# Round trip of the output projection's low weight parts through a DRAM scratch tensor during layer 0, with the counts on the table semaphore

A Trainium2 kernel in raw Bass, reviewed for correctness before it was run.

## The reference

~~~python
import numpy as np
import jax
import jax.numpy as jnp
def _softmax(x, axis=-1):
    return jax.nn.softmax(x, axis=axis)
def _gelu(x):
    return jax.nn.gelu(x, approximate=True)
def _silu(x):
    return jax.nn.silu(x)
def _sigmoid(x):
    return jax.nn.sigmoid(x)
def _layernorm(x, axis=-1, eps=1e-05):
    m = jnp.mean(x, axis=axis, keepdims=True)
    v = jnp.var(x, axis=axis, keepdims=True)
    return (x - m) / jnp.sqrt(v + eps)
def _scatter_add(tgt, idx, src, axis=0):
    return tgt.at[idx].add(src)
def _segment_sum(src, seg, n):
    return jax.ops.segment_sum(src, seg, n)
kernel_name = 'mk_cond_resid_d2_seqx_r2_de2641'
def setup_inputs(seed: int=0):
    np.random.seed(seed)
    _w = jnp.asarray
    def _rec_inputs():
        import jax
        import jax.numpy as jnp
        _rk = jax.random.key(seed)
        x = -0.0002928 + 1 * jax.random.normal(jax.random.fold_in(_rk, 1), (32, 128, 512), jnp.float32)
        _lenS = 128 - jax.random.randint(jax.random.fold_in(_rk, 7), (32,), 0, max(1, 128 // 4) + 1, jnp.int32)
        _lenS2 = 128 - jax.random.randint(jax.random.fold_in(_rk, 8), (32,), 0, max(1, 128 // 4) + 1, jnp.int32)
        fside_16xSxS_0 = -5.72187e-05 + 0.999849 * jax.random.normal(jax.random.fold_in(_rk, 11), (16, 128, 128), jnp.float32)
        cond_64 = -0.0265395 + 0.99382 * jax.random.normal(jax.random.fold_in(_rk, 13), (32, 64), jnp.float32)
        _validS = jnp.arange(128)[None, :] < _lenS[:, None]
        _validS2 = jnp.arange(128)[None, :] < _lenS2[:, None]
        _causal = jnp.tril(jnp.ones((128, 128), dtype=bool))
        mask_BxS_bk0 = jnp.logical_not(jnp.broadcast_to(_validS[:, :], (32, 128)))
        mask_BxS_bf1 = jnp.ones((32, 128), dtype=bool)
        return (x, fside_16xSxS_0, cond_64, mask_BxS_bk0, mask_BxS_bf1)
    x, fside_16xSxS_0, cond_64, mask_BxS_bk0, mask_BxS_bf1 = _rec_inputs()
    def _L0_cond_setup():
        import jax, jax.numpy as jnp
        import numpy as np
        B, N, DIM, H, DH = (2, 1024, 512, 16, 64)
        INNER = H * DH
        EPS = 1e-05
        def layernorm(x, g):
            mean = jnp.mean(x, axis=-1, keepdims=True)
            var = jnp.var(x, axis=-1, keepdims=True)
            return (x - mean) * jax.lax.rsqrt(var + EPS) * g
        key = jax.random.key(seed)
        ks = jax.random.split(key, 10)
        x = jax.random.normal(ks[0], (B, N, DIM), dtype=jnp.float32)
        attn_bias = jax.random.normal(ks[1], (H, N, N), dtype=jnp.float32)
        mask = jax.random.randint(ks[2], (B, N), 0, 2).astype(bool)
        g_in = jnp.ones((DIM,), dtype=jnp.float32)
        null_attn_bias = jax.random.normal(ks[3], (H,), dtype=jnp.float32)
        null_kv = jax.random.normal(ks[4], (2, DH), dtype=jnp.float32)
        Wq = jax.random.normal(ks[5], (DIM, INNER), dtype=jnp.float32) * 0.02
        Wkv = jax.random.normal(ks[6], (DIM, 2 * DH), dtype=jnp.float32) * 0.02
        Wo = jax.random.normal(ks[7], (INNER, DIM), dtype=jnp.float32) * 0.02
        g_out = jnp.ones((DIM,), dtype=jnp.float32)
        return {'x': x, 'attn_bias': attn_bias, 'mask': mask, 'g_in': g_in, 'null_attn_bias': null_attn_bias, 'null_kv': null_kv, 'Wq': Wq, 'Wkv': Wkv, 'Wo': Wo, 'g_out': g_out}
    _L0_cond_all = _L0_cond_setup()
    _L0_cond_in = {k: v for k, v in _L0_cond_all.items() if k in ('g_in', 'null_attn_bias', 'Wq', 'Wkv', 'Wo', 'g_out')}
    del _L0_cond_all
    def _L1_cond_setup():
        import jax, jax.numpy as jnp
        import numpy as np
        DIM = 512
        HEADS = 16
        DIM_HEAD = 64
        SCALE = 8.0
        def ln(x, g, eps=1e-05):
            mean = x.mean(axis=-1, keepdims=True)
            var = ((x - mean) ** 2).mean(axis=-1, keepdims=True)
            return (x - mean) * jax.lax.rsqrt(var + eps) * g
        def l2norm(t):
            n = jnp.maximum(jnp.linalg.norm(t, axis=-1, keepdims=True), 1e-12)
            return t / n
        def rel_pos_bias(n, w0, b0, g0, w1, b1, g1, w2, b2, dtype):
            pos = jnp.arange(-n + 1, n, dtype=dtype)[:, None]
            h = jax.nn.silu(ln(pos @ w0 + b0, g0))
            h = jax.nn.silu(ln(h @ w1 + b1, g1))
            h = h @ w2 + b2
            i = jnp.arange(n)
            idx = i[:, None] - i[None, :] + n - 1
            bias = h[idx]
            return jnp.transpose(bias, (2, 0, 1))
        key = jax.random.key(seed)
        ks = jax.random.split(key, 16)
        b, n = (2, 1024)
        inner = HEADS * DIM_HEAD
        s = 0.02
        return {'x': jax.random.normal(ks[0], (b, n, DIM), jnp.float32), 'mask': jnp.ones((b, n), dtype=bool), 'g_norm': jnp.ones((DIM,), jnp.float32), 'Wq': jax.random.normal(ks[1], (DIM, inner), jnp.float32) * s, 'Wkv': jax.random.normal(ks[2], (DIM, 2 * DIM_HEAD), jnp.float32) * s, 'q_scale': jnp.ones((DIM_HEAD,), jnp.float32), 'k_scale': jnp.ones((DIM_HEAD,), jnp.float32), 'null_kv': jax.random.normal(ks[3], (2, DIM_HEAD), jnp.float32), 'null_attn_bias': jax.random.normal(ks[4], (HEADS,), jnp.float32), 'w0': jax.random.normal(ks[5], (1, DIM), jnp.float32) * s, 'b0': jnp.zeros((DIM,), jnp.float32), 'g0': jnp.ones((DIM,), jnp.float32), 'w1': jax.random.normal(ks[6], (DIM, DIM), jnp.float32) * s, 'b1': jnp.zeros((DIM,), jnp.float32), 'g1': jnp.ones((DIM,), jnp.float32), 'w2': jax.random.normal(ks[7], (DIM, HEADS), jnp.float32) * s, 'b2': jnp.zeros((HEADS,), jnp.float32), 'Wout': jax.random.normal(ks[8], (inner, DIM), jnp.float32) * s, 'g_out': jnp.ones((DIM,), jnp.float32)}
    _L1_cond_all = _L1_cond_setup()
    _L1_cond_in = {k: v for k, v in _L1_cond_all.items() if k in ('g_norm', 'Wq', 'Wkv', 'q_scale', 'k_scale', 'null_attn_bias', 'w0', 'b0', 'g0', 'w1', 'b1', 'g1', 'w2', 'b2', 'Wout', 'g_out')}
    del _L1_cond_all
    return {'x': x, 'fside_16xSxS_0': fside_16xSxS_0, 'cond_64': cond_64, 'mask_BxS_bk0': mask_BxS_bk0, 'mask_BxS_bf1': mask_BxS_bf1, 'L0_cond_g_in': _L0_cond_in['g_in'], 'L0_cond_null_attn_bias': _L0_cond_in['null_attn_bias'], 'L0_cond_Wq': _L0_cond_in['Wq'], 'L0_cond_Wkv': _L0_cond_in['Wkv'], 'L0_cond_Wo': _L0_cond_in['Wo'], 'L0_cond_g_out': _L0_cond_in['g_out'], 'L1_cond_g_norm': _L1_cond_in['g_norm'], 'L1_cond_Wq': _L1_cond_in['Wq'], 'L1_cond_Wkv': _L1_cond_in['Wkv'], 'L1_cond_q_scale': _L1_cond_in['q_scale'], 'L1_cond_k_scale': _L1_cond_in['k_scale'], 'L1_cond_null_attn_bias': _L1_cond_in['null_attn_bias'], 'L1_cond_w0': _L1_cond_in['w0'], 'L1_cond_b0': _L1_cond_in['b0'], 'L1_cond_g0': _L1_cond_in['g0'], 'L1_cond_w1': _L1_cond_in['w1'], 'L1_cond_b1': _L1_cond_in['b1'], 'L1_cond_g1': _L1_cond_in['g1'], 'L1_cond_w2': _L1_cond_in['w2'], 'L1_cond_b2': _L1_cond_in['b2'], 'L1_cond_Wout': _L1_cond_in['Wout'], 'L1_cond_g_out': _L1_cond_in['g_out']}
def reference(x, fside_16xSxS_0, cond_64, mask_BxS_bk0, mask_BxS_bf1, L0_cond_g_in, L0_cond_null_attn_bias, L0_cond_Wq, L0_cond_Wkv, L0_cond_Wo, L0_cond_g_out, L1_cond_g_norm, L1_cond_Wq, L1_cond_Wkv, L1_cond_q_scale, L1_cond_k_scale, L1_cond_null_attn_bias, L1_cond_w0, L1_cond_b0, L1_cond_g0, L1_cond_w1, L1_cond_b1, L1_cond_g1, L1_cond_w2, L1_cond_b2, L1_cond_Wout, L1_cond_g_out):
    import jax
    import jax.numpy as jnp
    def _L0_cond_ref(x, attn_bias, mask, g_in, null_attn_bias, null_kv, Wq, Wkv, Wo, g_out):
        import jax, jax.numpy as jnp
        import numpy as np
        B, N, DIM, H, DH = (2, 1024, 512, 16, 64)
        INNER = H * DH
        EPS = 1e-05
        def layernorm(x, g):
            mean = jnp.mean(x, axis=-1, keepdims=True)
            var = jnp.var(x, axis=-1, keepdims=True)
            return (x - mean) * jax.lax.rsqrt(var + EPS) * g
        b, n, _ = x.shape
        scale = DH ** (-0.5)
        xn = layernorm(x, g_in)
        q = (xn @ Wq).reshape(b, n, H, DH).transpose(0, 2, 1, 3) * scale
        kv = xn @ Wkv
        k, v = (kv[..., :DH], kv[..., DH:])
        nk = jnp.broadcast_to(null_kv[0], (b, 1, DH))
        nv = jnp.broadcast_to(null_kv[1], (b, 1, DH))
        k = jnp.concatenate([nk, k], axis=1)
        v = jnp.concatenate([nv, v], axis=1)
        sim = jnp.einsum('bhid,bjd->bhij', q, k)
        null_col = jnp.broadcast_to(null_attn_bias[:, None, None], (H, n, 1))
        bias = jnp.concatenate([null_col, attn_bias], axis=-1)
        sim = sim + bias
        neg = -jnp.finfo(sim.dtype).max
        j = n + 1
        causal_mask = jnp.triu(jnp.ones((n, j), dtype=bool), k=j - n + 1)
        sim = jnp.where(causal_mask, neg, sim)
        mask_p = jnp.pad(mask, ((0, 0), (1, 0)), constant_values=True)
        sim = jnp.where(mask_p[:, None, None, :], sim, neg)
        attn = jax.nn.softmax(sim, axis=-1)
        out = jnp.einsum('bhij,bjd->bhid', attn, v)
        out = out.transpose(0, 2, 1, 3).reshape(b, n, INNER)
        out = out @ Wo
        return layernorm(out, g_out)
    def _L1_cond_ref(x, mask, g_norm, Wq, Wkv, q_scale, k_scale, null_kv, null_attn_bias, w0, b0, g0, w1, b1, g1, w2, b2, Wout, g_out):
        import jax, jax.numpy as jnp
        import numpy as np
        DIM = 512
        HEADS = 16
        DIM_HEAD = 64
        SCALE = 8.0
        def ln(x, g, eps=1e-05):
            mean = x.mean(axis=-1, keepdims=True)
            var = ((x - mean) ** 2).mean(axis=-1, keepdims=True)
            return (x - mean) * jax.lax.rsqrt(var + eps) * g
        def l2norm(t):
            n = jnp.maximum(jnp.linalg.norm(t, axis=-1, keepdims=True), 1e-12)
            return t / n
        def rel_pos_bias(n, w0, b0, g0, w1, b1, g1, w2, b2, dtype):
            pos = jnp.arange(-n + 1, n, dtype=dtype)[:, None]
            h = jax.nn.silu(ln(pos @ w0 + b0, g0))
            h = jax.nn.silu(ln(h @ w1 + b1, g1))
            h = h @ w2 + b2
            i = jnp.arange(n)
            idx = i[:, None] - i[None, :] + n - 1
            bias = h[idx]
            return jnp.transpose(bias, (2, 0, 1))
        b, n, _ = x.shape
        xn = ln(x, g_norm)
        q = (xn @ Wq).reshape(b, n, HEADS, DIM_HEAD).transpose(0, 2, 1, 3)
        kv = xn @ Wkv
        k, v = (kv[..., :DIM_HEAD], kv[..., DIM_HEAD:])
        nk = jnp.broadcast_to(null_kv[0], (b, 1, DIM_HEAD))
        nv = jnp.broadcast_to(null_kv[1], (b, 1, DIM_HEAD))
        k = jnp.concatenate([nk, k], axis=1)
        v = jnp.concatenate([nv, v], axis=1)
        q = l2norm(q) * q_scale
        k = l2norm(k) * k_scale
        sim = jnp.einsum('bhid,bjd->bhij', q, k) * SCALE
        bias = rel_pos_bias(n, w0, b0, g0, w1, b1, g1, w2, b2, q.dtype)
        null_bias = jnp.broadcast_to(null_attn_bias[:, None, None], (HEADS, n, 1))
        attn_bias = jnp.concatenate([null_bias, bias], axis=-1)
        sim = sim + attn_bias
        neg = -jnp.finfo(sim.dtype).max
        causal = jnp.triu(jnp.ones((n, n + 1), dtype=bool), k=2)
        sim = jnp.where(causal, neg, sim)
        m = jnp.pad(mask, ((0, 0), (1, 0)), constant_values=True)[:, None, None, :]
        sim = jnp.where(m, sim, neg)
        attn = jax.nn.softmax(sim, axis=-1)
        out = jnp.einsum('bhij,bjd->bhid', attn, v)
        out = out.transpose(0, 2, 1, 3).reshape(b, n, HEADS * DIM_HEAD)
        return ln(out @ Wout, g_out)
    x = x + _L0_cond_ref(x, fside_16xSxS_0, mask_BxS_bk0, L0_cond_g_in, L0_cond_null_attn_bias, cond_64, L0_cond_Wq, L0_cond_Wkv, L0_cond_Wo, L0_cond_g_out)
    x = x + _L1_cond_ref(x, mask_BxS_bf1, L1_cond_g_norm, L1_cond_Wq, L1_cond_Wkv, L1_cond_q_scale, L1_cond_k_scale, cond_64, L1_cond_null_attn_bias, L1_cond_w0, L1_cond_b0, L1_cond_g0, L1_cond_w1, L1_cond_b1, L1_cond_g1, L1_cond_w2, L1_cond_b2, L1_cond_Wout, L1_cond_g_out)
    return x
_drawn_inputs = setup_inputs
def setup_inputs(seed=0):
    import zlib
    import numpy as np
    out = dict(_drawn_inputs(seed))
    spreads = {'L0_cond_g_in': (1.0, 0.536),
     'L0_cond_g_out': (1.0, 0.2),
     'L1_cond_g_norm': (1.0, 0.2),
     'L1_cond_q_scale': (1.0, 0.572),
     'L1_cond_k_scale': (1.0, 0.2),
     'L1_cond_b0': (0.0, 0.303),
     'L1_cond_g0': (1.0, 0.6),
     'L1_cond_b1': (0.0, 0.8),
     'L1_cond_g1': (1.0, 0.6),
     'L1_cond_b2': (0.0, 0.8),
     'L1_cond_g_out': (1.0, 0.2)}
    factors = {'L1_cond_w0': 2.866}
    for name, (base, spread) in spreads.items():
        noise = np.random.default_rng([zlib.crc32(name.encode()), seed]).standard_normal(out[name].shape)
        drawn = base * np.exp(spread * noise) if base else spread * noise
        out[name] = jnp.asarray(drawn.astype(out[name].dtype))
    for name, factor in factors.items():
        out[name] = (out[name] * factor).astype(out[name].dtype)
    return out
~~~

## The kernel before

This version passed the check below.

Parts that the change does not touch are left out, as marked.

~~~python
from contextlib import ExitStack
import concourse.bass as bass
from concourse import mybir
ALU = mybir.AluOpType
ACT = mybir.ActivationFunctionType
AX = mybir.AxisListType
F32 = mybir.dt.float32
F32R = mybir.dt.float32r
I32 = mybir.dt.int32
U8 = mybir.dt.uint8
P = 128
B = 32
D = 512
H = 16
DH = 64
INNER = H * DH
LAYERS = 2
N = LAYERS * B
KC = D // P
OC = INNER // P
QKV = INNER + 2 * DH
HALF = P // 2
LOW = P + 2
UP = HALF + 2
LOWS = 2 * LOW
GW = 2 * LOW + 2 * UP
PW = 2 * P + 2 * HALF
G = 4
HG = H // G
PARTS = [(0, 6), (6, 6), (12, 4)]
EPS = 1e-5
TINY = 1e-24
BIG = 1e38
FIRST, LAST = 4, B - 4
def low_blocks(t):
    return t[:, 0:LOWS].rearrange("p (e j) -> p e j", e=2)
def up_blocks(t):
    return t[:, LOWS:GW].rearrange("p (e j) -> p e j", e=2)
def block_columns(k):
    return (k * LOW, (k + 1) * LOW) if k < 2 else (LOWS + (k - 2) * UP, LOWS + (k - 1) * UP)
def part_columns(p):
    first, count = PARTS[p]
    return first * DH, QKV if p == len(PARTS) - 1 else (first + count) * DH
def count(m, d=0):
    layer, b = m
    return b + (layer * B + 1 + d)
def wait(e, sem, m, d=0, by=1):
    value = count(m, d) * by
    if not (isinstance(value, int) and value <= 0):
        e.wait_ge(sem, value)
def wait_in_layer1(e, sem, m, d=0):
    value = m[1] + (1 + d)
    if not (isinstance(value, int) and value <= 0):
        e.wait_ge(sem, value)
def step_count(at):
    return count(at(3)) if at(3) is not None else count(at(-1), 4)
def is_item(m, layer, b):
    return isinstance(m[1], int) and m == (layer, b)
def opens_layer(m):
    return is_item(m, m[0], 0)
def item_of(n):
    return lambda d: ((n + d) // B, (n + d) % B) if 0 <= n + d < N else None
def stream(e, step, between=None):
    def straight(first, last):
        for n in range(first, last):
            if between:
                between(n)
            step(item_of(n))
    straight(0, FIRST)
    for layer in range(LAYERS):
        with e.Fori(FIRST, LAST + 1) as i:
            step(lambda d: (layer, i + d))
        straight(layer * B + LAST + 1, (layer + 1) * B + FIRST if layer + 1 < LAYERS else N + 2)
def build(nc, x, bias0, cond, mask0, mask1, g_in, null_bias, wq, wkv, wo, g_out, q_scale, k_scale,
          w0, b0, g0, w1, b1, g1, w2, b2, out):
    x_mid = nc.dram_tensor("x_mid", (B, P, D), F32, kind="Internal").ap()
    table = nc.dram_tensor("bias_table", (H, P, 2 * P), F32, kind="Internal").ap()
    x_of = [x, x_mid]
    out_of = [x_mid, out]
    with ExitStack() as ctx:
        def sb(name, shape, dt=F32):
            return ctx.enter_context(nc.sbuf_tensor(name, shape, dt))
        def psum(name):
            return ctx.enter_context(nc.psum_tensor(name, [P, 512], F32))
        def sem(name):
            return ctx.enter_context(nc.semaphore(name))
        def sems(name, n):
            return [sem(f"{name}{i}") for i in range(n)]
        wq_h = sb("wq_h", [P, KC, QKV], F32R)
        wq_l = sb("wq_l", [P, KC, QKV], F32R)
        wo_h = sb("wo_h", [P, OC, D], F32R)
        wo_l = sb("wo_l", [P, OC, D], F32R)
        wq_raw = sb("wq_raw", [P, KC, QKV])
        wo_raw = sb("wo_raw", [P, OC, D])
        bias = sb("bias", [P, LAYERS, G, GW])
        causal = sb("causal", [P, P])
        causal_low = sb("causal_low", [P, P])
        causal_up = sb("causal_up", [P, HALF])
        mask = sb("mask", [P, LAYERS, B, P], U8)
        g_in_sb = sb("g_in_sb", [P, LAYERS, KC])
        g_out_sb = sb("g_out_sb", [P, LAYERS, D])
        null_bias_sb = sb("null_bias_sb", [P, LAYERS, H])
        null_k = sb("null_k", [P, DH])
        null_k_col = sb("null_k_col", [P, 1])
        qs_col = sb("qs_col", [P, 1])
        ks_col = sb("ks_col", [P, 1])
        null_kn = sb("null_kn", [P, LAYERS])
        null_v = sb("null_v", [P, DH])
        null_v_col = sb("null_v_col", [P, 1])
        qs = sb("qs", [P, DH])
        k_mul = sb("k_mul", [P, DH])
        nk_sq = sb("nk_sq", [P, DH])
        nk_ss = sb("nk_ss", [P, 2])
        ident = sb("ident", [P, P])
        minus_half = sb("minus_half", [P, 8])
        x_in = sb("x_in", [P, D])
        x_res = sb("x_res", [P, D])
        xn = sb("xn", [P, D])
        xt_h = sb("xt_h", [P, KC, P], F32R)
        xt_l = sb("xt_l", [P, KC, P], F32R)
        q_nat = sb("q_nat", [P, INNER])
        squares = sb("squares", [P, 6 * DH])
        k_nat = sb("k_nat", [P, 2, DH])
        v_raw = sb("v_raw", [P, DH])
        moments = sb("moments", [P, 2, 6])
        mean_var = sb("mean_var", [P, 2, 2])
        var_eps = sb("var_eps", [P, 2])
        rstd = sb("rstd", [P, 2])
        ss = sb("ss", [P, H + 1])
        ssc = sb("ssc", [P, H + 1])
        rnorm = sb("rnorm", [P, H + 1])
        qt_h = sb("qt_h", [P, G, 2, P], F32R)
        qt_l = sb("qt_l", [P, G, 2, P], F32R)
        kt_h = sb("kt_h", [P, 2, LOW], F32R)
        kt_l = sb("kt_l", [P, 2, LOW], F32R)
        v_h = sb("v_h", [P, 3, P], F32R)
        v_l = sb("v_l", [P, 3, P], F32R)
        mask_row = sb("mask_row", [P, LOW])
        bias_g = sb("bias_g", [P, 2, GW])
        s_sb = sb("s_sb", [P, 2, GW])
        neg_m = sb("neg_m", [P, H])
        esum = sb("esum", [P, H])
        rden = sb("rden", [P, H])
        p_raw = sb("p_raw", [P, 2, GW])
        p_sb = sb("p_sb", [P, 2, PW])
        pt_h = sb("pt_h", [P, G, PW], F32R)
        pt_l = sb("pt_l", [P, G, PW], F32R)
        ot_h = sb("ot_h", [P, OC, P], F32R)
        ot_l = sb("ot_l", [P, OC, P], F32R)
        y_out = sb("y_out", [P, 2, D])
        y_t, x_out = y_out[:, 0, :], y_out[:, 1, :]
        w1_sb = sb("w1_sb", [P, KC, D])
        w2_sb = sb("w2_sb", [P, KC, H])
        b2_col = sb("b2_col", [H, 1])
        pos_i = sb("pos_i", [P, 1], I32)
        pos = sb("pos", [P, 1])
        table_sb = squares[0:H, 0:2 * P]
        g1_b = sb("g1_b", [P, D])
        row_of = lambda t: t[:, :, :].rearrange("p a j -> p (a j)")[:, 0:D]
        w0_b, b0_b, b1_b = row_of(p_raw), row_of(s_sb), wq_raw[:, 0, 0:D]
        g_b = [row_of(p_sb), g1_b[:, :]]
        net_moments = sb("net_moments", [P, 6])
        net_mean_var = sb("net_mean_var", [P, 2])
        net_var_eps = sb("net_var_eps", [P, 1])
        net_rstd = sb("net_rstd", [P, 1])
        net = wq_raw[:, 2, 0:D]
        net_t = wq_raw[:, 3, 0:D].rearrange("p (c t) -> p c t", c=KC)
        net_e = wq_raw[:, 1, 0:D]
        bank_s = [psum("bank_s0"), psum("bank_s1")]
        bank_p = psum("bank_p")
        bank_q = [psum("bank_q0"), psum("bank_q1")]
        bank_o = psum("bank_o")
        bank_t = psum("bank_t")
        bank_y = psum("bank_y")
        wq_loaded = sems("wq_loaded", 3)
        wo_loaded = sem("wo_loaded")
        g_in_loaded = sems("g_in_loaded", LAYERS)
        nulls_loaded = sem("nulls_loaded")
        null_bias_loaded = sem("null_bias_loaded")
        small_loaded = sem("small_loaded")
        mask_loaded = sems("mask_loaded", LAYERS)
        g_out_loaded = sem("g_out_loaded")
        net_rows_loaded = sem("net_rows_loaded")
        null_scaled = sem("null_scaled")
        act_warm = sem("act_warm")
        null_col = sem("null_col")
        bias0_loaded = sem("bias0_loaded")
        net_loaded = sem("net_loaded")
        table_stored = sem("table_stored")
        bias1_loaded = sem("bias1_loaded")
        consts_ready = sem("consts_ready")
        causal_ready = sem("causal_ready")
        nk_step = sem("nk_step")
        nulls_placed = sem("nulls_placed")
        wq_h_ready = sems("wq_h_ready", 3)
        wq_ready = sems("wq_ready", 3)
        wo_h_ready = sem("wo_h_ready")
        wo_ready = sems("wo_ready", 2)
        net_step = sem("net_step")
        x_loaded = sem("x_loaded")
        res_loaded = sem("res_loaded")
        x_stored = sem("x_stored")
        x_moments = sem("x_moments")
        y_moments = sem("y_moments")
        mean_var_done = sem("mean_var_done")
        var_eps_done = sem("var_eps_done")
        rstd_done = sem("rstd_done")
        xn_ready = sem("xn_ready")
        xt_psum = sem("xt_psum")
        xt_h_ready = sem("xt_h_ready")
        xt_ready = sem("xt_ready")
        q_psum = sems("q_psum", 3)
        q_copied = sem("q_copied")
        squares_ready = sems("squares_ready", 3)
        q_sum = sems("q_sum", 3)
        q_clamp = sems("q_clamp", 3)
        q_norm = sems("q_norm", 3)
        q_done = sems("q_done", 3)
        qt_psum = sems("qt_psum", 2)
        qt_h_ready = sems("qt_h_ready", 2)
        qt_ready = sems("qt_ready", 2)
        kt_psum = sem("kt_psum")
        kt_h_ready = sem("kt_h_ready")
        kt_ready = sem("kt_ready")
        v_h_ready = sem("v_h_ready")
        v_ready = sem("v_ready")
        mask_ready = sem("mask_ready")
        bias_ready = sems("bias_ready", G)
        s_psum = sems("s_psum", G)
        s_ready = sems("s_ready", G)
        neg_m_ready = sems("neg_m_ready", G)
        exp_ready = sems("exp_ready", G)
        rden_ready = sems("rden_ready", G)
        p_ready = sems("p_ready", G)
        pt_psum = sems("pt_psum", G)
        pt_h_ready = sems("pt_h_ready", G)
        pt_ready = sems("pt_ready", G)
        pv_psum = sems("pv_psum", 2)
        ot_h_ready = sems("ot_h_ready", 2)
        ot_ready = sems("ot_ready", 2)
        wo_half = sems("wo_half", 2)
        y_out_of_psum = sem("y_out_of_psum")
        x_out_ready = sem("x_out_ready")
        WQ_LOADS = [1, 1, 2]
        SMALL_LOADS = 9
        BIAS_LOADS = 8
        NET_ROW_LOADS = 3
        NET_LOADS = 5
        (POS, PRE1, ST1, MV1, VE1, RSTD1, CEN1, GAIN1, EXP1, PLUS1, REC1, SILU1, TP1, TCOPY1,
         MM1, PRE2, ST2, MV2, VE2, RSTD2, CEN2, GAIN2, EXP2, PLUS2, REC2, SILU2, TP2, TCOPY2,
         MM2, TABLE) = range(1, 31)
        block = ctx.enter_context(nc.Block())
        @block.sync
        def _(e):
            def load_wq(layer):
                for p, (first, n) in enumerate(PARTS):
                    cols = slice(first * DH, (first + n) * DH)
                    e.dma_start(wq_raw[:, :, cols], wq[layer][:, cols].rearrange("(c p) n -> p c n", p=P))\
                        .then_inc(wq_loaded[p], 16)
                e.dma_start(wq_raw[:, :, INNER:QKV], wkv[layer].rearrange("(c p) n -> p c n", p=P))\
                    .then_inc(wq_loaded[2], 16)
            def load_wo(layer):
                e.dma_start(wo_raw[:, :, :], wo[layer].rearrange("(c p) n -> p c n", p=P)).then_inc(wo_loaded, 16)
            def row(v):
                return v.rearrange("(a n) -> a n", a=1)
            def net_row(dst, src):
                e.dma_start(dst, row(src).broadcast_to([P, D])).then_inc(net_rows_loaded, 16)
            def net_load(dst, src):
                e.dma_start(dst, src).then_inc(net_loaded, 16)
            def load_x(m):
                e.dma_start(x_in[:, :], x_of[m[0]][m[1]]).then_inc(x_loaded, 16)
            def low_and_up(layer, pair):
                rows = slice(pair * HALF, (pair + 1) * HALF)
                groups = bias[rows, layer, :, :]
                low = groups[:, :, 0:LOWS].rearrange("p g (e j) -> p g e j", e=2)[:, :, :, 2:LOW]
                up = groups[:, :, LOWS:GW].rearrange("p g (e j) -> p g e j", e=2)[:, :, :, 2:UP]
                return low, up
            def load_bias0(pair):
                heads = bias0.rearrange("(g r e) i j -> r i g e j", g=G, r=2)
                low, up = low_and_up(0, pair)
                for k in range(2):
                    e.dma_start(low[:, :, k, :], heads[pair, HALF:P, :, k, :]).then_inc(bias0_loaded, 16)
                    e.dma_start(up[:, :, k, :], heads[pair, 0:HALF, :, k, 0:HALF]).then_inc(bias0_loaded, 16)
            def load_mask(layer):
                m = (mask0, mask1)[layer].rearrange("(a b) s -> a b s", a=1)
                e.dma_start(mask[:, layer, :, :], m.broadcast_to([P, B, P])).then_inc(mask_loaded[layer], 16)
            def load_bias1():
                line, head = 2 * P - 1, 2 * P * P
                for pair in range(2):
                    low, up = low_and_up(1, pair)
                    for dst, first, keys in ((low, HALF, P), (up, 0, HALF)):
                        for k in range(2):
                            shifted = bass.AP(table.tensor, (2 * pair + k) * head + first * line + P - 1,
                                              [[line, HALF], [HG * head, G], [1, keys]])
                            e.dma_start(dst[:, :, k, :], shifted).then_inc(bias1_loaded, 16)
            def step(at):
                if (m := at(-1)) is not None:
                    wait(e, x_out_ready, m, -1)
                    e.dma_start(x_res[:, :], x_of[m[0]][m[1]]).then_inc(res_loaded, 16)
                if (m := at(3)) is not None:
                    wait(e, xn_ready, m, -1)
                    if m[0] == 1:
                        e.wait_ge(x_stored, (m[1] + 1) * 16)
                    load_x(m)
                if (m := at(0)) is not None:
                    bulk(m)
                if (m := at(-1)) is not None:
                    wait(e, x_out_ready, m)
                    e.dma_start(out_of[m[0]][m[1]], x_out).then_inc(x_stored, 16)
            def bulk(m):
                if is_item(m, 0, 3):
                    e.wait_ge(net_step, TABLE)
                    e.dma_start(table, table_sb.unsqueeze(1).broadcast_to([H, P, 2 * P])).then_inc(table_stored, 16)
                if is_item(m, 0, B - 3):
                    load_wq(1)
                if is_item(m, 0, B - 2):
                    e.wait_ge(table_stored, 16)
                    load_bias1()
                if is_item(m, 0, B - 1):
                    for half in range(2):
                        e.wait_ge(wo_ready[half], 1)
                    load_wo(1)
            load_x((0, 0))
            load_wq(0)
            for dst, src in ((w0_b, w0[0]), (b0_b, b0), (g_b[0], g0)):
                net_row(dst, src)
            load_bias0(0)
            wait(e, xn_ready, (0, 0))
            load_x((0, 1))
            load_bias0(1)
            load_mask(0)
            load_wo(0)
            for p in range(3):
                e.wait_ge(wq_ready[p], 1)
            net_load(w1_sb[:, :, :], w1.rearrange("(c p) n -> p c n", p=P))
            net_load(b1_b, row(b1).broadcast_to([P, D]))
            net_load(g_b[1], row(g1).broadcast_to([P, D]))
            net_load(w2_sb[:, :, :], w2.rearrange("(c p) n -> p c n", p=P))
            net_load(b2_col[:, :], b2.rearrange("(h a) -> h a", a=1))
            wait(e, xn_ready, (0, 1))
            load_x((0, 2))
            for layer in range(LAYERS):
                e.dma_start(g_out_sb[:, layer, :], row(g_out[layer]).broadcast_to([P, D])).then_inc(g_out_loaded, 16)
            load_mask(1)
            stream(e, step)
            e.wait_ge(x_stored, 16 * N)
        @block.gpsimd
        def _(e):
            e.memset(ident[:, :], 0.0).then_inc(consts_ready, 1)
            e.memset(minus_half[:, :], -0.5).then_inc(consts_ready, 1)
            e.iota(pos_i[:, :], pattern=[[0, 1]], base=P - 1, channel_multiplier=-1).then_inc(consts_ready, 1)
            e.wait_ge(consts_ready, 3)
            e.affine_select(out=ident[:, :], in_=ident[:, :], compare_op=ALU.not_equal, fill=1.0, base=0,
                            pattern=[[-1, P]], channel_multiplier=1).then_inc(consts_ready, 1)
            def row(v):
                return v.rearrange("(a n) -> a n", a=1)
            def small(dst, src):
                e.dma_start(dst, src).then_inc(small_loaded, 16)
            def load_small():
                for layer in range(LAYERS):
                    e.dma_start(null_bias_sb[:, layer, :], row(null_bias[layer]).broadcast_to([P, H]))\
                        .then_inc(null_bias_loaded, 16)
                for half in range(2):
                    rows = slice(half * DH, (half + 1) * DH)
                    small(null_v_col[rows, :], cond[1:2, :].rearrange("a d -> d a"))
                    small(qs_col[rows, :], q_scale.rearrange("(d a) -> d a", a=1))
                    small(ks_col[rows, :], k_scale.rearrange("(d a) -> d a", a=1))
                small(null_k[:, :], cond[0:1, :].broadcast_to([P, DH]))
                small(qs[:, :], row(q_scale).broadcast_to([P, DH]))
                small(k_mul[:, :], row(k_scale).broadcast_to([P, DH]))
                e.dma_start(g_in_sb[:, 1, :], g_in[1].rearrange("(c p) -> p c", p=P),
                            allow_slow_non_contiguous=True).then_inc(g_in_loaded[1], 16)
            def null_norm():
                e.wait_ge(nk_step, 4)
                e.tensor_tensor(nk_ss[:, 1:2], nk_ss[:, 0:1], minus_half[:, 0:1], ALU.pow).then_inc(nk_step, 1)
            def net_deviation(ve):
                e.wait_ge(net_step, ve)
                e.tensor_tensor(net_rstd[:, :], net_var_eps[:, :], minus_half[:, 0:1], ALU.pow).then_inc(net_step, 1)
            def blocks_of(layer, rows):
                groups = bias[rows, layer, :, :]
                return [groups[:, :, 0:LOWS].rearrange("p g (e j) -> p g e j", e=2),
                        groups[:, :, LOWS:GW].rearrange("p g (e j) -> p g e j", e=2)]
            def causal_masks():
                e.memset(causal[:, :], 0.0)
                e.memset(causal_low[:, :], 0.0)
                e.memset(causal_up[:, :], 0.0).then_inc(causal_ready, 1)
                e.wait_ge(causal_ready, 1)
                e.affine_select(out=causal[:, :], in_=causal[:, :], compare_op=ALU.is_ge, fill=-BIG, base=0,
                                pattern=[[-1, P]], channel_multiplier=1)
                e.affine_select(out=causal_low[:, :], in_=causal_low[:, :], compare_op=ALU.is_ge, fill=-BIG,
                                base=HALF, pattern=[[-1, P]], channel_multiplier=1)
                e.affine_select(out=causal_up[:, :], in_=causal_up[:, :], compare_op=ALU.is_ge, fill=-BIG,
                                base=-HALF, pattern=[[-1, HALF]], channel_multiplier=1).then_inc(causal_ready, 1)
                e.wait_ge(causal_ready, 2)
                e.tensor_copy(causal_low[HALF:P, :], causal[HALF:P, :]).then_inc(causal_ready, 1)
                e.wait_ge(causal_ready, 3)
                e.tensor_copy(causal_up[0:HALF, :], causal[0:HALF, 0:HALF]).then_inc(causal_ready, 1)
                e.wait_ge(causal_ready, 4)
            def never_seen():
                e.memset(mask_row[:, 0:2], 0.0)
                for layer in range(LAYERS):
                    for blocks in blocks_of(layer, slice(0, P)):
                        last = e.memset(blocks[:, :, :, 1], -BIG)
                last.then_inc(nulls_placed, 1)
            def place_nulls(layer):
                placed = 4 * layer
                for pair in range(2):
                    rows = slice(pair * HALF, (pair + 1) * HALF)
                    of_pair = null_bias_sb[rows, layer, :].rearrange("p (g r e) -> p r g e", g=G, r=2)
                    for blocks in blocks_of(layer, rows):
                        placed += 1
                        e.wait_ge(nulls_placed, placed)
                        e.tensor_copy(blocks[:, :, :, 0], of_pair[:, pair, :, :]).then_inc(nulls_placed, 1)
                e.wait_ge(nulls_placed, placed + 1)
            def mask_bias0():
                e.wait_ge(bias0_loaded, 16 * BIAS_LOADS)
                e.wait_ge(causal_ready, 4)
                low, up = blocks_of(0, slice(0, P))
                for blocks, seen, keys in ((low, causal_low, P), (up, causal_up, HALF)):
                    keyed = blocks[:, :, :, 2:2 + keys]
                    for g in range(G):
                        last = e.tensor_tensor(keyed[:, g, :, :], keyed[:, g, :, :],
                                               seen[:, :].unsqueeze(1).broadcast_to([P, 2, keys]), ALU.add)
                last.then_inc(causal_ready, 1)
            def output_weights(layer, half):
                for c in range(4 * half, 4 * half + 4):
                    e.wait_ge(wo_h_ready, OC * layer + c + 1)
                    last = e.tensor_tensor(wo_l[:, c, :], wo_raw[:, c, :], wo_h[:, c, :].bitcast(F32), ALU.subtract)
                last.then_inc(wo_ready[half], 1)
            def start_output(m):
                if is_item(m, 0, 0):
                    output_weights(0, 1)
            def between(n):
                if n == 1:
                    net_deviation(VE2)
                if n == 2:
                    null_norm()
            def masked_bias(m, g):
                if opens_layer(m):
                    if m[0] == 0:
                        e.wait_ge(causal_ready, 5)
                    else:
                        e.wait_ge(bias1_loaded, 16 * BIAS_LOADS)
                if g == 1:
                    wait(e, mask_ready, m)
                wait(e, s_ready[(g + 2) % G], m, -1 if g < 2 else 0)
                to, of = bias_g[:, g % 2, :], bias[:, m[0], g, :]
                e.tensor_tensor(low_blocks(to), low_blocks(of),
                                mask_row[:, :].unsqueeze(1).broadcast_to([P, 2, LOW]), ALU.add)
                e.tensor_tensor(up_blocks(to), up_blocks(of),
                                mask_row[:, 0:UP].unsqueeze(1).broadcast_to([P, 2, UP]), ALU.add)\
                    .then_inc(bias_ready[g], 1)
            def normalise(m, g):
                wait(e, rden_ready[g], m)
                wait(e, pt_psum[(g + 2) % G], m, -1 if g < 2 else 0)
                of, to, r = p_raw[:, g % 2, :], p_sb[:, g % 2, :], rden[:, HG * g:HG * (g + 1)].unsqueeze(2)
                e.tensor_tensor(to[:, 0:2 * P].rearrange("p (e j) -> p e j", e=2), low_blocks(of)[:, :, 2:LOW],
                                r[:, 0:2, :].broadcast_to([P, 2, P]), ALU.mult)
                e.tensor_tensor(to[:, 2 * P:PW].rearrange("p (e j) -> p e j", e=2), up_blocks(of)[:, :, 2:UP],
                                r[:, 2:4, :].broadcast_to([P, 2, HALF]), ALU.mult).then_inc(p_ready[g], 1)
            def norms(m, p):
                if m[0] == 0:
                    return
                first, n = PARTS[p]
                n += p == 2
                wait_in_layer1(e, q_sum[p], m)
                e.nop(nofuse=True)
                e.tensor_scalar(ssc[:, first:first + n], ss[:, first:first + n], TINY, None, ALU.max)\
                    .then_inc(q_clamp[p], 1)
                wait_in_layer1(e, q_clamp[p], m)
                e.tensor_tensor(rnorm[:, first:first + n], ssc[:, first:first + n], minus_half[:, 0:n], ALU.pow)\
                    .then_inc(q_norm[p], 1)
            def inverse_deviations(at):
                if at(3) is None and at(-1) is None:
                    return
                e.wait_ge(var_eps_done, step_count(at))
                e.tensor_tensor(rstd[:, :], var_eps[:, :], minus_half[:, 0:2], ALU.pow).then_inc(rstd_done, 1)
            def step(at):
                def on(d, stage, *which):
                    if at(d) is not None:
                        stage(at(d), *which)
                on(0, masked_bias, 3)
                on(0, normalise, 0)
                on(1, norms, 0)
                on(1, norms, 1)
                on(0, normalise, 1)
                on(1, norms, 2)
                on(0, normalise, 2)
                on(0, start_output)
                on(0, normalise, 3)
                on(1, masked_bias, 1)
                on(1, masked_bias, 0)
                inverse_deviations(at)
                on(1, masked_bias, 2)
            causal_masks()
            inverse_deviations(item_of(-3))
            load_small()
            never_seen()
            e.wait_ge(null_bias_loaded, 16 * LAYERS)
            place_nulls(0)
            place_nulls(1)
            mask_bias0()
            inverse_deviations(item_of(-2))
            masked_bias((0, 0), 1)
            net_deviation(VE1)
            masked_bias((0, 0), 0)
            masked_bias((0, 0), 2)
            inverse_deviations(item_of(-1))
            stream(e, step, between)
        @block.scalar
        def _(e):
            def load_g_in(layer):
                e.dma_start(g_in_sb[:, layer, :], g_in[layer].rearrange("(c p) -> p c", p=P),
                            allow_slow_non_contiguous=True).then_inc(g_in_loaded[layer], 16)
            load_g_in(0)
            for half in range(2):
                rows = slice(half * DH, (half + 1) * DH)
# ... lines 518 to 596 left out
            def split_ot(m, half):
                wait(e, pv_psum[half], m)
                if is_item(m, 0, 0) and half == 0:
                    e.wait_ge(small_loaded, 16 * SMALL_LOADS)
                wait(e, wo_half[half], m, -1)
# ... lines 602 to 635 left out
            def start_output(m, half):
                if is_item(m, 0, 0):
                    output_weights(0, half)
            def start_exp(m):
                if is_item(m, 0, 1):
                    net_silu(GAIN2, EXP2)
            def start_copy(m, b, tp, copy):
                if is_item(m, 0, b):
                    net_copy(tp, copy)
            def next_output(m, half):
                if is_item(m, 0, B - 1):
                    output_weights(1, half)
            def next_weights(m, p):
                if is_item(m, 0, B - 1):
                    project_weights(1, p)
            first = (0, 0)
# ... lines 652 to 664 left out
        def _(e):
# ... lines 666 to 702 left out
            def output_weights(layer, half):
                for c in range(4 * half, 4 * half + 4):
                    e.wait_ge(wo_h_ready, OC * layer + c + 1)
                    last = e.tensor_tensor(wo_l[:, c, :], wo_raw[:, c, :], wo_h[:, c, :].bitcast(F32), ALU.subtract)
                last.then_inc(wo_ready[half], 1)
            def net_stats(pre, st, mv):
# ... lines 709 to 739 left out
            def net_second_layer(m):
                if is_item(m, 0, 0):
                    e.wait_ge(net_step, MM1)
                    e.wait_ge(net_loaded, 16 * NET_LOADS)
                    e.tensor_tensor(net, bank_y[:, :], b1_b, ALU.add).then_inc(net_step, 1)
                    net_stats(PRE2, ST2, MV2)
            def net_second_norm(m):
                if is_item(m, 0, 1):
                    net_norm(RSTD2, CEN2, g_b[1])
            def net_second_silu(m, quarters):
                if is_item(m, 0, 1):
                    net_silu(EXP2, PLUS2, REC2, quarters)
            def net_table(m):
                if is_item(m, 0, 3):
                    e.wait_ge(net_step, MM2)
                    e.memset(table_sb[:, P:2 * P], -BIG)
# ... lines 756 to 885 left out
            def y_center(m):
                if is_item(m, 0, 0):
                    e.wait_ge(g_out_loaded, 16 * LAYERS)
                wait(e, mean_var_done, m, 4)
# ... lines 890 to 949 left out
            def start_output(m):
                if is_item(m, 0, 0):
                    output_weights(0, 0)
            def next_output(m, half):
                if is_item(m, 0, B - 1):
                    output_weights(1, half)
            def next_weights(m, p):
                if is_item(m, 0, B - 1):
                    project_weights(1, p)
            def between(n):
# ... lines 960 to 988 left out
        def _(e):
# ... lines 990 to 999 left out
            def net_first_transposes(m):
                if is_item(m, 0, 0):
                    wait(e, xt_ready, m, 1)
                    net_transposes(SILU1, TP1)
            def net_product(m):
                if is_item(m, 0, 0):
                    e.wait_ge(net_step, TCOPY1)
                    e.wait_ge(net_loaded, 16 * NET_LOADS)
                    product(bank_y[:, :], [(net_t[:, c, :], w1_sb[:, c, :]) for c in range(KC)]).then_inc(net_step, 1)
            def net_second_transposes(m):
                if is_item(m, 0, 2):
                    wait(e, kt_ready, m, 1)
                    net_transposes(SILU2, TP2)
            def net_table(m):
                if is_item(m, 0, 3):
                    e.wait_ge(net_step, TCOPY2)
                    product(bank_t[0:H, 0:P], [(w2_sb[:, c, :], net_t[:, c, :]) for c in range(KC)])\
# ... lines 1017 to 1090 left out
            def output(m, c0, c1):
                if opens_layer(m) and c0 % 4 == 0:
                    e.wait_ge(wo_ready[c0 // 4], m[0] + 1)
                if is_item(m, 0, 0) and c0 == 0:
                    e.wait_ge(net_step, PRE2)
                if c0 == 0:
# ... lines 1097 to 1099 left out
                for c in range(c0, c1):
                    for k, (a, b) in enumerate(((ot_h, wo_h), (ot_h, wo_l), (ot_l, wo_h))):
                        last = e.matmul(bank_y[:, :], a[:, c, :], b[:, c, :], start=(c == 0 and k == 0),
                                        stop=(c == OC - 1 and k == 2))
                if c1 % 4 == 0:
                    last.then_inc(wo_half[c1 // 4 - 1], 1)
# ... lines 1106 to 1142 left out
_INS = ["x", "fside_16xSxS_0", "cond_64", "mask_BxS_bk0", "mask_BxS_bf1",
# ... lines 1144 to 1147 left out
def kernel(**inputs):
# ... lines 1149 to 1154 left out
    for name in _INS:
        v = _np.ascontiguousarray(inputs[name])
        arrays[f"in_{name}"] = v
        a[name] = nc.dram_tensor(f"in_{name}", v.shape, _mybir.dt.from_np(v.dtype), kind="ExternalInput").ap()
    out = nc.dram_tensor("out_x", (B, P, D), F32, kind="ExternalOutput").ap()
# ... lines 1160 to 1169 left out
~~~

## The change

The change gives the split output weights a home in DRAM. Late in layer 0 the sync queue stores `wo_l` into a new internal tensor `w_split`, and one item later it loads the same bytes back into `wo_l`. Both transfers count on the existing semaphore `table_stored`, so the reload waits for 32 (table plus store) and the layer 1 bias load waits for 48 (table, store and reload). The values in `wo_l` should be the same before and after.

~~~diff
--- before.py
+++ after.py
@@ -74,8 +74,9 @@
 def build(nc, x, bias0, cond, mask0, mask1, g_in, null_bias, wq, wkv, wo, g_out, q_scale, k_scale,
           w0, b0, g0, w1, b1, g1, w2, b2, out):
     x_mid = nc.dram_tensor("x_mid", (B, P, D), F32, kind="Internal").ap()
     table = nc.dram_tensor("bias_table", (H, P, 2 * P), F32, kind="Internal").ap()
+    wd = nc.dram_tensor("w_split", (P, OC, D), F32R, kind="Internal").ap()
     x_of = [x, x_mid]
     out_of = [x_mid, out]
     with ExitStack() as ctx:
         def sb(name, shape, dt=F32):
@@ -312,10 +313,15 @@
                     e.wait_ge(net_step, TABLE)
                     e.dma_start(table, table_sb.unsqueeze(1).broadcast_to([H, P, 2 * P])).then_inc(table_stored, 16)
                 if is_item(m, 0, B - 3):
                     load_wq(1)
+                if is_item(m, 0, B - 9):
+                    e.dma_start(wd, wo_l[:, :, :]).then_inc(table_stored, 16)
+                if is_item(m, 0, B - 8):
+                    e.wait_ge(table_stored, 32)
+                    e.dma_start(wo_l[:, :, :], wd).then_inc(table_stored, 16)
                 if is_item(m, 0, B - 2):
-                    e.wait_ge(table_stored, 16)
+                    e.wait_ge(table_stored, 48)
                     load_bias1()
                 if is_item(m, 0, B - 1):
                     for half in range(2):
                         e.wait_ge(wo_ready[half], 1)
~~~

## The check

The check is the build for the chip, then a run in the instruction-level simulator with its race detector on. The run must end, and the outputs must be finite and agree with the reference within bounds. The ways it can end:

A. it passes
B. a data race: two accesses to the same memory (SBUF, PSUM or DRAM) that nothing orders, a PSUM bank conflict among them
C. a semaphore race: a wait that different increments can meet, or an increment or clear that is not ordered with a wait and can change what the wait sees
D. deadlock or hang: instructions wait on each other for ever, whether the build finds the cycle, the simulator stops, or the run times out
E. NaN or inf turns up in an output or on the way
F. wrong values: finite, but they differ from the reference by more than the check allows
G. a read of memory that was never written or still holds another tile's data, or an access out of bounds
H. the build refuses the kernel: no space, an operand or instruction that the hardware rules do not allow, or a check of the builder such as low-precision accumulation
I. the chip stops the program with an error

## The review, before the run

**Are the new transfers issued at all?** This is the riskiest point. Both sit in `bulk(m)` behind `is_item(m, 0, B - 9)` and `is_item(m, 0, B - 8)`, that is items 23 and 24 of layer 0. `is_item` is `isinstance(m[1], int) and m == (layer, b)`, so it is true only where the item number is a Python integer.

`stream` makes such items only in `straight`. With `FIRST, LAST = 4, B - 4` = 4, 28, the calls of `step` are:
- `straight(0, 4)`: `at(0)` is items 0 to 3 of layer 0.
- `with e.Fori(4, 29) as i: step(lambda d: (layer, i + d))`: the body is traced once, and `i + 0` is a loop value, not an int. Items 4 to 28 are all here.
- `straight(29, 36)`: `at(0)` is (0,29) to (0,31), then (1,0) to (1,3).
- The layer 1 loop, then `straight(61, 66)`.

Items 23 and 24 lie inside 4 to 28. In the traced loop body `m[1]` is not an int, so both conditions are False. No straight call ever yields (0,23) or (0,24). Neither `e.dma_start(wd, wo_l[:, :, :])` nor the reload is emitted. The older sites (0,3), (0,29), (0,30) and (0,31) all fall in straight stretches, which is why they worked.

**`table_stored`, increments against waits.**
- Increments: the table store at (0,3) gives 16, and the two new transfers give 0. The total is 16.
- Waits: `e.wait_ge(table_stored, 32)` is not emitted. `e.wait_ge(table_stored, 48)` is emitted, because B - 2 = 30 is in `straight(29, 36)`.
- The wait needs 48 and the semaphore stops at 16, short by exactly the two missing DMAs.

**What stops.** At n = 30 the sync queue loads `x_res` for item 29 and `x_in` for (1,1), then enters `bulk((0,30))` and blocks for ever.
- The store of item 29 comes after `bulk` in the same step and is never issued, so `x_stored` stays at 29·16.
- `load_bias1()` never runs, so `bias1_loaded` stays 0 and GpSimd's `e.wait_ge(bias1_loaded, 16 * BIAS_LOADS)` cannot pass.
- `x_res` for item 30 and `load_wo(1)` never come either, so the other engines run out of work.

The Trainium skill's page "Debugging Trainium Hangs" puts unsatisfiable semaphore waits first among kernel-level causes, and this is one.

**Race on `wo_l`.** If the transfers were issued, the reload would write `wo_l` while TensorE reads it in `(ot_h, wo_l)`. Nothing on the sync queue waits on `wo_half` there, and TensorE has no wait on the reload. That would be a data race, but with neither transfer in the program it cannot occur.

**Semaphore race on `table_stored`.** Only one increment remains, and it is a DMA's full 16. No two DMAs share the count in flight, so this is closed.

**Space, shapes, dtypes.** `wd` is (P, OC, D) in F32R, matching `wo_l`. It is 2 MiB of DRAM and takes no SBUF, PSUM or semaphore. An unused internal tensor is not a likely reason for refusal.

**Uninitialised reads, NaN, wrong values.** Arithmetic and engine programs are unchanged, and `wd` is never read. The previous version passed, so items before 29 behave as before. The final `e.wait_ge(x_stored, 16 * N)` cannot be reached, so no outputs are compared.

**Could the loop index be an int?** `wait` guards with `isinstance(value, int) and value <= 0` so that it can pass loop expressions on. A `with` body also runs only once in Python. An int index would break the existing loop, so this is closed.

Least trust: the `is_item(m, 0, B - 9)` and `is_item(m, 0, B - 8)` guards together with `e.wait_ge(table_stored, 48)`.

Chances: A 1%, B 3%, C 1%, D 93%, E 0%, F 0.5%, G 0.5%, H 1%, I 0%.

Forecast: D.

## The result

The version deadlocked.

~~~text
DeadlockException: Deadlock detected!
simulate(): machine quiescent with 18 timeline(s) still parked — deadlock:
  core 0 I-148: parked on SemWait { wait: SyncWait { sync_type: semaphore, id: 118, ant_name: Some("table_stored"), wait_mode: sem_ge_imm, wait_value: Some(48), wait_reg: None }, receive_overhead_ns: 0 }
  core 0 I-1627: parked on SemWait { wait: SyncWait { sync_type: semaphore, id: 171, ant_name: Some("kt_psum"), wait_mode: sem_ge_imm, wait_value: Some(33), wait_reg: None }, receive_overhead_ns: 4 }
  core 0 I-3107: parked on SemWait { wait: SyncWait { sync_type: semaphore, id: 134, ant_name: Some("x_loaded"), wait_mode: sem_ge_imm, wait_value: Some(560), wait_reg: None }, receive_overhead_ns: 7 }
  core 0 I-3109: parked on DeviceAcquire { device: Engine { engine: DVE, component: WAIT_STAGE }, role: OTHER, parts: DeviceParts { mask: 65535, mode: 0 } }
  core 0 I-3111: parked on DeviceAcquire { device: Engine { engine: DVE, component: WAIT_STAGE }, role: OTHER, parts: DeviceParts { mask: 65535, mode: 0 } }
  core 0 I-3113: parked on DeviceAcquire { device: Engine { engine: DVE, component: WAIT_STAGE }, role: OTHER, parts: DeviceParts { mask: 65535, mode: 0 } }
  core 0 I-3115: parked on DeviceAcquire { device: Engine { engine: DVE, component: WAIT_STAGE }, role: OTHER, parts: DeviceParts { mask: 65535, mode: 0 } }
  core 0 I-3117: parked on DeviceAcquire { device: Engine { engine: DVE, component: WAIT_STAGE }, role: OTHER, parts: DeviceParts { mask: 65535, mode: 0 } }
  core 0 I-3118: parked on DeviceAcquire { device: Engine { engine: DVE, component: WAIT_STAGE }, role: OTHER, parts: DeviceParts { mask: 65535, mode: 0 } }
  core 0 I-3119: parked on DeviceAcquire { device: Engine { engine: DVE, component: WAIT_STAGE }, role: OTHER, parts: DeviceParts { mask: 65535, mode: 0 } }
  core 0 I-3120: parked on DeviceAcquire { device: Engine { engine: DVE, component: WAIT_STAGE }, role: OTHER, parts: DeviceParts { mask: 65535, mode: 0 } }
  core 0 I-5341: parked on DeviceAcquire { device: Engine { engine: PE, component: WAIT_STAGE }, role: OTHER, parts: DeviceParts { mask: 65535, mode: 0 } }
  core 0 I-5341: parked on SemWait { wait: SyncWait { sync_type: semaphore, id: 170, ant_name: Some("qt_ready1"), wait_mode: sem_ge_imm, wait_value: Some(33), wait_reg: None }, receive_overhead_ns: 29 }
  core 0 I-5344: parked on DeviceAcquire { device: Engine { engine: PE, component: WAIT_STAGE }, role: OTHER, parts: DeviceParts { mask: 65535, mode: 0 } }
  core 0 I-613: parked on SemWait { wai
~~~

## The repair

A later version passed the same check. Against the failing version:

~~~diff
--- before.py
+++ after.py
@@ -69,19 +69,19 @@
     straight(0, FIRST)
     for layer in range(LAYERS):
         with e.Fori(FIRST, LAST + 1) as i:
             step(lambda d: (layer, i + d))
         straight(layer * B + LAST + 1, (layer + 1) * B + FIRST if layer + 1 < LAYERS else N + 2)
 def build(nc, x, bias0, cond, mask0, mask1, g_in, null_bias, wq, wkv, wo, g_out, q_scale, k_scale,
           w0, b0, g0, w1, b1, g1, w2, b2, out):
     x_mid = nc.dram_tensor("x_mid", (B, P, D), F32, kind="Internal").ap()
     table = nc.dram_tensor("bias_table", (H, P, 2 * P), F32, kind="Internal").ap()
-    wd = nc.dram_tensor("w_split", (P, OC, D), F32R, kind="Internal").ap()
+    wd = nc.dram_tensor("w_split", (P, OC, D), F32, kind="Internal").ap()
     x_of = [x, x_mid]
     out_of = [x_mid, out]
     with ExitStack() as ctx:
         def sb(name, shape, dt=F32):
             return ctx.enter_context(nc.sbuf_tensor(name, shape, dt))
         def psum(name):
             return ctx.enter_context(nc.psum_tensor(name, [P, 512], F32))
         def sem(name):
             return ctx.enter_context(nc.semaphore(name))
@@ -182,18 +182,19 @@
         mask_loaded = sems("mask_loaded", LAYERS)
         g_out_loaded = sem("g_out_loaded")
         net_rows_loaded = sem("net_rows_loaded")
         null_scaled = sem("null_scaled")
         act_warm = sem("act_warm")
         null_col = sem("null_col")
         bias0_loaded = sem("bias0_loaded")
         net_loaded = sem("net_loaded")
         table_stored = sem("table_stored")
+        reloaded = sem("reloaded")
         bias1_loaded = sem("bias1_loaded")
         consts_ready = sem("consts_ready")
         causal_ready = sem("causal_ready")
         nk_step = sem("nk_step")
         nulls_placed = sem("nulls_placed")
         wq_h_ready = sems("wq_h_ready", 3)
         wq_ready = sems("wq_ready", 3)
         wo_h_ready = sem("wo_h_ready")
         wo_ready = sems("wo_ready", 2)
@@ -308,25 +309,22 @@
                 if (m := at(-1)) is not None:
                     wait(e, x_out_ready, m)
                     e.dma_start(out_of[m[0]][m[1]], x_out).then_inc(x_stored, 16)
             def bulk(m):
                 if is_item(m, 0, 3):
                     e.wait_ge(net_step, TABLE)
                     e.dma_start(table, table_sb.unsqueeze(1).broadcast_to([H, P, 2 * P])).then_inc(table_stored, 16)
                 if is_item(m, 0, B - 3):
                     load_wq(1)
-                if is_item(m, 0, B - 9):
-                    e.dma_start(wd, wo_l[:, :, :]).then_inc(table_stored, 16)
-                if is_item(m, 0, B - 8):
+                if is_item(m, 0, B - 3):
+                    e.dma_start(wd, wo_l[:, :, :].bitcast(F32)).then_inc(table_stored, 16)
+                if is_item(m, 0, B - 2):
                     e.wait_ge(table_stored, 32)
-                    e.dma_start(wo_l[:, :, :], wd).then_inc(table_stored, 16)
-                if is_item(m, 0, B - 2):
-                    e.wait_ge(table_stored, 48)
                     load_bias1()
                 if is_item(m, 0, B - 1):
                     for half in range(2):
                         e.wait_ge(wo_ready[half], 1)
                     load_wo(1)
             load_x((0, 0))
             load_wq(0)
             for dst, src in ((w0_b, w0[0]), (b0_b, b0), (g_b[0], g0)):
                 net_row(dst, src)
@@ -475,35 +473,42 @@
                     .then_inc(q_clamp[p], 1)
                 wait_in_layer1(e, q_clamp[p], m)
                 e.tensor_tensor(rnorm[:, first:first + n], ssc[:, first:first + n], minus_half[:, 0:n], ALU.pow)\
                     .then_inc(q_norm[p], 1)
             def inverse_deviations(at):
                 if at(3) is None and at(-1) is None:
                     return
                 e.wait_ge(var_eps_done, step_count(at))
                 e.tensor_tensor(rstd[:, :], var_eps[:, :], minus_half[:, 0:2], ALU.pow).then_inc(rstd_done, 1)
+            def reload(m):
+                if is_item(m, 0, B - 1):
+                    e.wait_ge(wo_half[1], B)
+                    e.wait_ge(table_stored, 32)
+                    e.dma_start(wo_l[:, :, :], wd).then_inc(reloaded, 16)
+                    e.wait_ge(reloaded, 16)
             def step(at):
                 def on(d, stage, *which):
                     if at(d) is not None:
                         stage(at(d), *which)
                 on(0, masked_bias, 3)
                 on(0, normalise, 0)
                 on(1, norms, 0)
                 on(1, norms, 1)
                 on(0, normalise, 1)
                 on(1, norms, 2)
                 on(0, normalise, 2)
                 on(0, start_output)
                 on(0, normalise, 3)
                 on(1, masked_bias, 1)
                 on(1, masked_bias, 0)
                 inverse_deviations(at)
                 on(1, masked_bias, 2)
+                on(-1, reload)
             causal_masks()
             inverse_deviations(item_of(-3))
             load_small()
             never_seen()
             e.wait_ge(null_bias_loaded, 16 * LAYERS)
             place_nulls(0)
             place_nulls(1)
             mask_bias0()
             inverse_deviations(item_of(-2))
~~~

## Which parts matter

Each of these was run through the same check:

- only the part of the repair at lines 78 to 78 (from `wd = nc.dram_tensor("w_split", (P, OC, D), F32R, kind="Internal").ap()`) of the failing version: deadlocked, as before
- only the part of the repair at lines 191 to 191 (from `bias1_loaded = sem("bias1_loaded")`) of the failing version: deadlocked, as before
- only the part of the repair at lines 317 to 323 (from `if is_item(m, 0, B - 9):`) of the failing version: was refused by the build ("ValueError: only gpsimd can initiate dmas that cast (dtypes that differ, or float32r to float32r), but attempted to cast in_=AP(tensor=SBTensorHandle(name='wo_l', shape=VecI64([128, 8, 512]), dtype=dt.float32, base_partition=0, manual_sbuf_range=None, manual_base_name=None, donated_from=None), offset=0, ap=[[4096, 128], [512, 8], [1, 512]], const_val=None, runtime_checks=(), dep_tracking_offset=None) to out=AP(tensor=DRamTensorHandle(name='w_split', shape=VecI64([128, 8, 512]), dtype=dt.float32r, base_partition=0, manual_sbuf_range=None, manual_base_name")
- the repair without its part at lines 78 to 78 (from `wd = nc.dram_tensor("w_split", (P, OC, D), F32R, kind="Internal").ap()`) of the failing version: was refused by the build ("ValueError: only gpsimd can initiate dmas that cast (dtypes that differ, or float32r to float32r), but attempted to cast in_=AP(tensor=SBTensorHandle(name='wo_l', shape=VecI64([128, 8, 512]), dtype=dt.float32, base_partition=0, manual_sbuf_range=None, manual_base_name=None, donated_from=None), offset=0, ap=[[4096, 128], [512, 8], [1, 512]], const_val=None, runtime_checks=(), dep_tracking_offset=None) to out=AP(tensor=DRamTensorHandle(name='w_split', shape=VecI64([128, 8, 512]), dtype=dt.float32r, base_partition=0, manual_sbuf_range=None, manual_base_name")
- the repair without its part at lines 317 to 323 (from `if is_item(m, 0, B - 9):`) of the failing version: deadlocked, as before
- the repair without its part at lines 501 to 501 (from `causal_masks()`) of the failing version: passed the check

## Why

**The fault.** Two new DMAs sit behind guards that no traced step meets, while a raised wait sits behind a guard that one does.

`is_item` is `isinstance(m[1], int) and m == (layer, b)`. In `stream`, `FIRST, LAST` are 4 and 28, so layer 0 items 4 to 28 reach `bulk` only inside `with e.Fori(FIRST, LAST + 1) as i:`, where `m[1]` for `at(0)` is `i + d`, a loop value. The guards `is_item(m, 0, B - 9)` and `is_item(m, 0, B - 8)` name items 23 and 24, so neither DMA is emitted. Item `B - 2` = 30 lies in the next `straight(29, 36)`, so `e.wait_ge(table_stored, 48)` is emitted.

**Order on the sync queue.** The one emitted increment comes first, from the table store at item 3, and gives 16. The wait for 48 follows in the step for item 30. It has no holder to wait for: 32 of the 48 counts are nowhere in the program. This is a wait with missing increments, not a cycle.

**The message.** I-148 is parked on `table_stored` with `wait_value: Some(48)`. I-3107 waits for `x_loaded` at 560 = 35·16, which is item (1,2). The sync queue has issued three loads before the stream and one in each of steps 0 to 30, 34 in all or 544. The 35th belongs to step 31, behind the stuck wait. `kt_psum` and `qt_ready1` at 33 are counts of item (1,0); the lines linking them to the stall are left out.

**Support from the part runs.** With only the line 78 change, `wd` is F32, so the sync reload would copy F32 into the F32R `wo_l`. The builder refuses casts outside gpsimd, yet that version built and deadlocked. This fits a reload that was never emitted.

**The repair.** The part at lines 317 to 323 removes the deadlock. It moves the store to item `B - 3` = 29, a straight step, and lowers the wait to 32, which equals 16 + 16. Without this part the repair still deadlocks. This is a cure: the store is now issued and counted.

That part alone is refused by the build, because the store is now traced and its F32R destination counts as a cast. The Trainium skill's page "DMA: Bandwidth & Descriptors" says a cast must be issued from GpSimd and that a float32r destination always casts. Line 78, which makes `wd` F32, is therefore also needed. It answers a second fault that the dead guards had hidden.

The call `on(-1, reload)` is not needed to pass: the repair without it passed, with no reload emitted. So `reload` and the semaphore `reloaded` have nothing to do with the deadlock. They put the reload on GpSimd, after `e.wait_ge(wo_half[1], B)`. Lines 78 and 317 to 323 with nothing else were not run; the passing run without the call adds only an uncalled function and an unused semaphore.

**Not settled.** Whether the original reload at item 24 would have raced with TensorE's reads of `wo_l` was not run. The printed lines do not fully show what orders the repair's reload against layer 1's writes of `wo_l`; the check reported no race there.

## On a chip

Yes, by the code: the sync queue would wait for a count of 48 on a semaphore that nothing raises above 16, so the run would hang until it timed out. The Trainium skill's page "Debugging Trainium Hangs" lists an unsatisfiable set of semaphore waits among the causes of kernel hangs. No chip run is shown.

## The review in hindsight

The review was right, and the message bears it out at `table_stored` and 48. The deciding step was to ask first "Are the new transfers issued at all?", to list which items reach `bulk` as Python integers, and only then to count increments: 16 against 48.

There is one gap, which did not touch the letter. Under "Space, shapes, dtypes" the review says "`wd` is (P, OC, D) in F32R, matching `wo_l`" and treats equal dtypes as safe. It did not ask whether the sync queue may make that transfer at all. A float32r destination always counts as a cast, and casts belong to GpSimd. The part runs show the build refusing an F32R destination from that queue.

For the same reason the paragraph on `wo_l` leaves out a nearer failure. It says that issued transfers "would be a data race". By the builder's wording, "float32r to float32r", the build would have refused them before any race could be observed; that exact form was not run.

## What to carry to other kernels

When a guard compares an item number with a constant, check which items are Python integers at trace time and which exist only as a loop variable. Then count a semaphore's increments over emitted instructions alone, each as often as it runs: an increment behind a false guard and a wait behind a true one that needs it make a hang. Code that is never traced is never checked by the builder either, so moving it into a live step can bring out a second fault, here a float32r DMA on a queue that may not cast.
